# A change to a kernel

A Trainium2 kernel in raw Bass for eight cores. Each change is traced through the code before it is run; then its result is given, and at the end why.

## The inputs

From the reference program:

~~~python
kernel_name = 'mk_cond_seq_d4_seqx_r4_31fcd0'
~~~

The reference program's inputs, by name, type and shape, before any split over the cores:

~~~text
x: float32 [16, 256, 256]
cond_2048: float32 [16, 512]
mask_BxSx1_fk1: float32 [16, 256, 1]
mask_BxS_ff1: float32 [16, 256]
mask_BxS_ik0: int32 [16, 256]
L0_cond_ln_w: float32 [256]
L0_cond_ln_b: float32 [256]
L0_cond_Wq: float32 [256, 256]
L0_cond_bq: float32 [256]
L0_cond_Wk: float32 [256, 256]
L0_cond_bk: float32 [256]
L0_cond_Wv: float32 [256, 256]
L0_cond_bv: float32 [256]
L0_cond_W_emb: float32 [512, 512]
L0_cond_b_emb: float32 [512]
L0_cond_ln2_w: float32 [256]
L0_cond_ln2_b: float32 [256]
L0_cond_W_out: float32 [256, 256]
L0_cond_b_out: float32 [256]
L1_cond_norm_w: float32 [256]
L1_cond_norm_b: float32 [256]
L1_cond_q_w: float32 [256, 256]
L1_cond_q_b: float32 [256]
L1_cond_k_w: float32 [256, 256]
L1_cond_k_b: float32 [256]
L1_cond_v_w: float32 [256, 256]
L1_cond_v_b: float32 [256]
L1_cond_emb_w: float32 [512, 512]
L1_cond_emb_b: float32 [512]
L1_cond_sb_norm_w: float32 [256]
L1_cond_sb_norm_b: float32 [256]
L1_cond_out_w: float32 [256, 256]
L1_cond_out_b: float32 [256]
L2_cond_norm_scale: float32 [256]
L2_cond_norm_bias: float32 [256]
L2_cond_Wq: float32 [256, 256]
L2_cond_bq: float32 [256]
L2_cond_Wk: float32 [256, 256]
L2_cond_bk: float32 [256]
L2_cond_Wv: float32 [256, 256]
L2_cond_bv: float32 [256]
L2_cond_film_emb_W: float32 [512, 512]
L2_cond_film_emb_b: float32 [512]
L2_cond_film_norm_scale: float32 [256]
L2_cond_film_norm_bias: float32 [256]
L2_cond_film_out_W: float32 [256, 256]
L2_cond_film_out_b: float32 [256]
L3_cond_ln_g: float32 [256]
L3_cond_ln_b: float32 [256]
L3_cond_ada_w: float32 [768, 512]
L3_cond_ada_b: float32 [768]
L3_cond_in_proj_w: float32 [1024, 256]
L3_cond_conv_w: float32 [512, 4]
L3_cond_conv_b: float32 [512]
L3_cond_x_proj_w: float32 [96, 512]
L3_cond_dt_proj_w: float32 [512, 64]
L3_cond_dt_proj_b: float32 [512]
L3_cond_A_log: float32 [512, 16]
L3_cond_D_param: float32 [512]
L3_cond_out_proj_w: float32 [256, 512]
~~~

## The kernel

This version passes the check below. Parts that the changes do not touch are left out, as marked.

~~~python
from contextlib import ExitStack
import numpy as np
import concourse.bass as bass
from concourse import mybir
F32 = mybir.dt.float32
BF16 = mybir.dt.bfloat16
I32 = mybir.dt.int32
ALU = mybir.AluOpType
ACT = mybir.ActivationFunctionType
AX = mybir.AxisListType
P = 128
CORES = 8
B, T, D = 2, 256, 256
# ... lines 14 to 19 left out
LANES = range(B)
# ... lines 21 to 28 left out
SH = HEADS[1]
DH = D // SH
HG = 4
GROUPS_OF_HEADS = SH // HG
HEAD_ROWS = P // HG
MAX_ROW, MASK_ROW = DH, DH + 1
PADDED = GROUPS_OF_HEADS * P
VW = 32
VECTORS = tuple((f"{n}{l}", FT) for l in range(3) for n in ("ln_w", "ln_b")) \
    + (("bk0", FT), ("bk2", FT), ("bq1", GROUPS_OF_HEADS), ("bk1", GROUPS_OF_HEADS)) \
# ... lines 39 to 44 left out
    def __init__(self, sem, per=1):
        self.sem, self.per = sem, per
    def nth(self, step, n):
        return step * self.per + n
def wait(eng, signal, step, n=1):
    eng.wait_ge(signal.sem, signal.nth(step, n))
# ... lines 51 to 61 left out
class Persistent:
    def __init__(self, nc, ctx):
        def sb(name, shape, dt=F32):
            return ctx.enter_context(nc.sbuf_tensor(name, shape, dt))
# ... lines 66 to 85 left out
def attention_layers(nc, a, keep):
    used = []
    with ExitStack() as ctx:
        def sb(name, shape, dt=F32):
            return ctx.enter_context(nc.sbuf_tensor(name, shape, dt))
# ... lines 91 to 104 left out
        keep2_raw = sb("keep2_raw", [P, B * TT], I32)
        keep2 = sb("keep2", [P, B * TT])
        keep_row = [col["keep0"], col["keep1"], keep2[:]]
# ... lines 108 to 123 left out
        k_feats = lanes("k_feats", [P, FT, T])
        k_negmax = lanes("k_negmax", [P, FT])
        k_sum = lanes("k_sum", [P, FT])
        k_rows = lanes("k_rows", [P, TT, D])
        q_rows = lanes("q_rows", [P, TT, D])
        q_max = lanes("q_max", [P, TT * max(HEADS)])
        q_rsum = lanes("q_rsum", [P, TT * max(HEADS)])
        q_feats = lanes("q_feats", [P, FT, T])
        v_rows = lanes("v_rows", [P, TT, D])
        v_bias = lanes("v_bias", [P, TT, D])
        att = lanes("att", [P, FT, P])
        y = lanes("y", [P, TT, D])
        mask_pad = lanes("mask_pad", [P, T])
        k_pad = lanes("k_pad", [P, GROUPS_OF_HEADS, T])
        q_pad = lanes("q_pad", [P, GROUPS_OF_HEADS, T])
        negmax = lanes("negmax", [P, TT, GROUPS_OF_HEADS, P])
        flat = [t[:].rearrange(pattern) for t, pattern in
                ((emb_w[0], "p k n -> p (k n)"), (w[0], "p k m n -> p (k m n)"), (emb_w[1], "p k n -> p (k n)"))]
        warm = sb("warm", [P, TT])
        v_heads = lanes("v_heads", [P, TT, SH, VW])
        probs = [t[:, at:at + HG * T].rearrange("p (h s t) -> p h s t", h=HG // 2, s=TT)
                 for t, at in ((flat[0], HG * T), (flat[1], HG * T), (flat[2], 0), (flat[2], HG * T))]
        y_heads = [flat[p][:, 0:HG * T].rearrange("p (g t) -> p g t", t=T) for p in LANES]
        y_rsum = lanes("y_rsum", [P, TT * SH])
        bank_a = [ctx.enter_context(nc.psum_tensor(f"bank_a_{p}", [P, 1024], F32)) for p in LANES]
        bank_b = [ctx.enter_context(nc.psum_tensor(f"bank_b_{p}", [P, 1024], F32)) for p in LANES]
        banks = [bank_a, bank_b]
        def upper(bank):
            return bank[:, 512:1024]
        emb_bank = [upper(bank) for bank in (bank_b[1], bank_a[0], bank_b[1], bank_a[0])]
        emb_ps = [upper(bank)[:, 0:2 * FT * B].rearrange("p (m b) -> p m b", b=B)
# ... lines 155 to 166 stand in the diff
            return bank[:, 0:TT * D].rearrange("p (t f) -> p t f", t=TT)
        def by_group(bank):
            return bank[:].rearrange("p (g t) -> p g t", g=GROUPS_OF_HEADS)
        def by_pair(bank):
            return bank[:].rearrange("p (h s t) -> p h s t", h=HG // 2, s=TT)
        h_turn = [[by_feat(bank_a[1]), by_feat(upper(bank_a[1]))] if l == 1 else [by_feat(bank_a[p]) for p in LANES]
                  for l in range(3)]
        h_out = [[by_row(bank_b[0]), by_row(upper(bank_b[0]))] if l == 1 else [by_row(bank_b[p]) for p in LANES]
                 for l in range(3)]
        def by_head(rows_tile, heads):
            return rows_tile.rearrange("p t (h e) -> p (t h) e", h=heads)
        def x_lane(p):
            return x[:, p * TT:(p + 1) * TT, :]
        x_in = [sem(f"x_in{p}") for p in LANES]
        vec_in, cond_in, mask_in = sem("vec_in"), sem("cond_in"), [sem(f"mask_in{l}") for l in range(3)]
        w_in = [sem(f"w_in{l}") for l in range(3)]
        w0_in = [sem("w0_qk_in"), sem("w0_vo_in")]
        emb_in = [sem(f"emb_in{l}") for l in range(4)]
        gate_b_in = sem("gate_b_in")
        made, ident_made, filled, keep_made = sem("made"), sem("ident_made"), sem("filled"), sem("keep_made")
        eps_added = [sem(f"eps_added_{p}") for p in LANES]
        cond_ready, emb_rowed, emb_copied, emb_done, mod_step = (
            sem(n) for n in ("cond_ready", "emb_rowed", "emb_copied", "emb_done", "mod_step"))
        pad_made = signals("pad_made")
        gate_done, gate_ready, rate_step = (sem(n) for n in ("gate_done", "gate_ready", "rate_step"))
        N_FILLS = 3 * B
        x_stats, x_rstd, x_normed = signals("x_stats"), signals("x_rstd"), signals("x_normed")
        x_turned, feats_ready = signals("x_turned"), signals("feats_ready")
        v_done, v_read, v_ready = signals("v_done"), signals("v_read"), signals("v_ready")
        y_ready, y_stats, y_rstd, y_normed = signals("y_ready"), signals("y_stats"), signals("y_rstd"), signals("y_normed")
        h_turned, h_ready, out_done = signals("h_turned"), signals("h_ready"), signals("out_done")
# ... lines 198 to 208 left out
        key_done, key_ready, query_done, query_ready = (
            signals(n) for n in ("key_done", "key_ready", "query_done", "query_ready"))
        raw_done, max_ready = signals("raw_done"), signals("max_ready")
        max_turned, query_shifted = signals("max_turned"), signals("query_shifted")
        scores_done, exp_ready, pv_done = signals("scores_done"), signals("exp_ready"), signals("pv_done")
        yh_ready, yh_turned, y_inverted = signals("yh_ready"), signals("yh_turned"), signals("y_inverted")
# ... lines 215 to 231 left out
        MOD_STEPS = 5
# ... lines 233 to 252 left out
        def tensor_begin(pe, l):
            for p in LANES:
                wait(pe, x_normed[p], l)
                turn_rows(pe, by_feat(bank_a[p]), rows[p], x_turned[p])
# ... lines 257 to 262 left out
        def tensor_end(pe, l):
            for p in LANES:
                turn_normed_y(pe, l, p)
            if l == 0:
                stay_warm(pe, upper(bank_a[1]), ident, 4)
            for p in LANES:
                project_h(pe, l, p)
        def tensor_linear(pe, l):
            i, v_first = LINEAR_STEP[l], l == 2
            for p in LANES:
                wait(pe, feats_ready[p], l)
                project_feats(pe, bank_b[p], feats[p], w[l][:, :, K, :], k_done[p])
            for p in LANES:
                project_rows(pe, by_row(bank_a[p]), feats[p], w[l][:, :, Q, :], q_done[p])
            if l == 0:
                pe.wait_ge(w0_in[1], 16)
            else:
                pe.wait_ge(mod_step, 3 * MOD_STEPS)
            for p in LANES:
                project_rows(pe, by_row(upper(bank_a[p])), feats[p], w[l][:, :, V, :], v_done[p])
            if l == 0:
                embed_rows(pe, 0)
            for p in LANES:
                wait(pe, k_normed[p] if v_first else k_exp[p], 0 if v_first else i)
                for t in range(TT):
                    for f in range(FT):
                        last = pe.transpose(by_row(bank_b[p])[:, t, f * P:(f + 1) * P],
# ... lines 290 to 292 left out
            turn_rows(pe, by_feat(upper(bank_b[0])), q_rows[0], q_turned[0])
            att_w, att_x = (v_rows, k_rows) if v_first else (k_rows, v_rows)
            for p in LANES:
                wait(pe, v_ready[p], l)
                wait(pe, k_ready[p], i)
                for f in range(FT):
                    for t in range(TT):
                        last = pe.matmul(bank_a[p][:, f * P:(f + 1) * P], att_w[p][:, t, f * P:(f + 1) * P],
                                         att_x[p][:, t, f * P:(f + 1) * P], start=(t == 0), stop=(t == TT - 1))
                last.then_inc(att_done[p].sem, 1)
            wait(pe, q_exp[1], i)
            turn_rows(pe, by_feat(upper(bank_b[1])), q_rows[1], q_turned[1])
            for p in LANES:
                wait(pe, att_ready[p], i)
                wait(pe, q_ready[p], i)
                for t in range(TT):
                    for f in range(FT):
                        last = pe.matmul(by_row(bank_b[p])[:, t, f * P:(f + 1) * P], q_feats[p][:, f, t * P:(t + 1) * P],
                                         att[p][:, f, :], start=True, stop=True)
                last.then_inc(y_done[p].sem, 1)
            if l == 0:
                embed_columns(pe, 0)
            else:
                embed_rows(pe, 3)
                embed_columns(pe, 3)
                embed_gate(pe)
        PAIRS_OF_HEADS = SH // 2
        def project_padded(pe, p, target, n, done, halves):
            for g in range(2 * halves[0], 2 * halves[-1] + 2):
                for k in range(FT):
                    last = pe.matmul(by_group(target[p])[:, g, :], w_pad[:, k, 1 - n, g * P:(g + 1) * P], feats[p][:, k, :],
                                     start=(k == 0), stop=(k == FT - 1))
                if g % 2 == 1:
                    last.then_inc(done[p].sem, 1)
        def head_rows(tile, j, g):
            return tile[j * HEAD_ROWS:(j + 1) * HEAD_ROWS, g, :]
        def scores(pe, slots, left, right, g, done):
            for half in range(TT):
                for j in range(HG):
                    last = pe.matmul(by_pair(slots[j // 2])[:, j % 2, half, :],
# ... lines 333 to 347 stand in the diff
            if free > PAIRS_OF_HEADS:
                wait(pe, exp_ready[1], 0, free - PAIRS_OF_HEADS)
            elif free > 0:
                wait(pe, exp_ready[0], 0, free)
            scores(pe, [score_ring[(n + i) % len(score_ring)] for i in range(2)], k_pad[p], q_pad[p], g, scores_done[p])
        def turn_max(pe, p):
            wait(pe, max_ready[p], 0, PAIRS_OF_HEADS)
            for g in range(GROUPS_OF_HEADS):
                for half in range(TT):
                    last = pe.transpose(by_group(max_slot[p])[:, g, half * P:(half + 1) * P], negmax[p][:, half, g, :], ident[:])
            last.then_inc(max_turned[p].sem, 1)
        def weigh_values(pe, p, g):
            wait(pe, exp_ready[p], 0, 2 * g + 2)
            for half in range(TT):
                for j in range(HG):
                    last = pe.matmul(by_group(head_slot)[j * VW:(j + 1) * VW, g, :], v_heads[p][:, half, g * HG + j, :],
                                     probs[score_unit(p, 2 * g + j // 2) % len(probs)][:, j % 2, half, :],
                                     start=(half == 0), stop=(half == TT - 1))
            last.then_inc(pv_done[p].sem, 1)
        def turn_heads(pe, p):
            wait(pe, yh_ready[p], 0)
            for t in range(TT):
                for g in range(SH // HG):
                    last = pe.transpose(turn_slot[p][:, (t * 4 + g) * P:(t * 4 + g + 1) * P],
                                        y_heads[p][:, g, t * P:(t + 1) * P], ident[:])
            last.then_inc(yh_turned[p].sem, 1)
# ... lines 374 to 401 stand in the diff
            wait(pe, query_shifted[0], 0)
            wait(pe, max_ready[1], 0, PAIRS_OF_HEADS - 2)
            key_scores(pe, 0, 0)
            turn_max(pe, 1)
            for p in LANES:
                for g in range(GROUPS_OF_HEADS):
                    if g + 1 < GROUPS_OF_HEADS:
                        key_scores(pe, p, g + 1)
                    elif p == 0:
                        key_scores(pe, 1, 0)
                    if g == 0:
                        if p == 0:
                            wait(pe, query_shifted[1], 0)
                        else:
                            wait(pe, yh_ready[0], 0)
                    if p == 1 and g + 1 == GROUPS_OF_HEADS:
                        turn_heads(pe, 0)
                    weigh_values(pe, p, g)
            turn_heads(pe, 1)
            for p in LANES:
                turn_normed_y(pe, l, p)
                project_h(pe, l, p)
            embed_rows(pe, 2)
            embed_columns(pe, 2)
        def scalar_begin(act, l):
            for p in LANES:
                wait(act, x_turned[p], l)
                for f in range(FT):
                    last = act.activation(feats[p][:, f, :], by_feat(bank_a[p])[:, f, :], ACT.Identity,
                                          bias=col[f"ln_b{l}"][:, f:f + 1], scale=col[f"ln_w{l}"][:, f:f + 1])
                last.then_inc(feats_ready[p].sem, 1)
        def scalar_end(act, l):
            act.wait_ge(mod_step, MOD_STEPS * (l + 1))
# ... lines 435 to 440 left out
        def scalar_linear(act, l):
# ... lines 442 to 453 left out
            for p in LANES:
                wait(act, k_turned[p], i)
                act.activation(k_rows[p][:], by_row(bank_b[p]), ACT.Copy).then_inc(k_ready[p].sem, 1)
            wait(act, q_shifted[1], i)
            act.activation(q_rows[1][:], q_rows[1][:], ACT.Exp).then_inc(q_exp[1].sem, 1)
            for p in LANES:
                wait(act, q_turned[p], i)
                act.activation(q_feats[p][:], by_feat(upper(bank_b[p])), ACT.Copy).then_inc(q_ready[p].sem, 1)
            if l == 0:
                act.activation(keep.decay_rate[:], col["a_log"], ACT.Exp).then_inc(rate_step, 1)
            act.activation(warm[:], keep.eps[:], ACT.Silu)
        def copy_rows(act, l):
            act.wait_ge(emb_rowed, l + 1)
            last = act.activation(emb_rows[l][:, 0:2 * D], emb_bank[l], ACT.Copy)
            if l == 3:
                last = act.activation(emb_rows[l][:, 2 * D:3 * D], gate_bank[:, 0:D], ACT.Copy)
            last.then_inc(emb_copied, 1)
        def scalar_softmax(act):
            for p in LANES:
                for g in range(GROUPS_OF_HEADS):
                    wait(act, query_done[p], 0, g // 2 + 1)
                    act.activation(q_pad[p][:, g, :], by_group(query_slot[p])[:, g, :], ACT.Identity,
                                   bias=col["bq1"][:, g:g + 1]).then_inc(query_ready[p].sem, 1)
            act.activation(warm[:], keep.eps[:], ACT.Exp)
            for p in LANES:
                for u in range(PAIRS_OF_HEADS):
                    n = score_unit(p, u)
                    wait(act, scores_done[p], 0, u // 2 + 1)
                    if n >= PAIRS_OF_HEADS + len(probs):
                        wait(act, pv_done[1], 0, (u - len(probs)) // 2 + 1)
                    elif n >= len(probs):
# ... lines 485 to 490 stand in the diff
            n = MOD_STEPS * l
            dve.wait_ge(emb_done, l + 1)
            dve.tensor_tensor(emb[l][:], emb_ps[l], col[f"emb_b{l}"].unsqueeze(2).broadcast_to([P, 2 * FT, B]), ALU.add)\
               .then_inc(mod_step, 1)
            dve.wait_ge(mod_step, n + 1)
            dve.tensor_scalar(gain[l][:], emb[l][:, scale, :], 1.0, None, ALU.add).then_inc(mod_step, 1)
            dve.wait_ge(mod_step, n + 2)
            dve.tensor_tensor(keep.mod_scale[l][:], gain[l][:], col[f"mod_w{l}"].unsqueeze(2).broadcast_to([P, FT, B]),
                              ALU.mult).then_inc(mod_step, 1)
            dve.tensor_tensor(gain[l][:], gain[l][:], col[f"mod_b{l}"].unsqueeze(2).broadcast_to([P, FT, B]), ALU.mult)\
               .then_inc(mod_step, 1)
            dve.wait_ge(mod_step, n + 4)
            dve.tensor_tensor(keep.mod_shift[l][:], gain[l][:], emb[l][:, shift, :], ALU.add).then_inc(mod_step, 1)
        def row_stats(dve, p, source, done):
            for t in range(TT):
                dve.bn_stats(stats[p][:, t, :], source[:, t, :])
            dve.drain()
            for t in range(TT):
                last = dve.bn_aggr(mean_var[p][:, t, :], stats[p][:, t, :])
            last.then_inc(done.sem, 1)
        def row_norm(dve, p, l, source, rstd_done, done):
            wait(dve, rstd_done, l)
            for t in range(TT):
                last = dve.tensor_scalar(rows[p][:, t, :], source[:, t, :], mean_var[p][:, t, 0:1], rstd[p][:, t:t + 1],
                                         ALU.subtract, ALU.mult)
            last.then_inc(done.sem, 1)
        def gpsimd_bias(pool, l):
            for p in LANES:
                if l == 1 and p == 0:
                    wait(pool, key_ready[0], 0, 1)
                elif l == 2 and p == 0:
# ... lines 522 to 525 left out
                                   keep_row[l][:, p * TT:(p + 1) * TT].unsqueeze(2).broadcast_to([P, TT, D]), ALU.mult)\
                    .then_inc(bias_kept[p].sem, 1)
        def gpsimd_rstd(pool, l, after):
            for p in LANES:
                if after == "x":
                    row_rstd(pool, p, l, x_stats[p], x_rstd[p], 2 * l + 1)
                else:
                    row_rstd(pool, p, l, y_stats[p], y_rstd[p], 2 * l + 2)
        def row_rstd(pool, p, l, stats_done, done, nth):
            wait(pool, stats_done, l)
            pool.tensor_tensor(rstd[p][:], mean_var[p][:, :, 1], keep.eps[:], ALU.add).then_inc(eps_added[p], 1)
            pool.wait_ge(eps_added[p], nth)
            pool.tensor_tensor(rstd[p][:], rstd[p][:], keep.minus_half[:], ALU.pow).then_inc(done.sem, 1)
        def x_norms(dve, l):
            for p in LANES:
                row_norm(dve, p, l, x_lane(p), x_rstd[p], x_normed[p])
        def add_bias(dve, l):
            for p in LANES:
                dve.tensor_tensor(x_lane(p), x_lane(p), row[l]["b_out"].unsqueeze(1).broadcast_to([P, TT, D]), ALU.add)\
                   .then_inc(bias_added[p].sem, 1)
        def add_x(dve, l, p):
            wait(dve, out_done[p], l)
            wait(dve, bias_added[p], l)
            dve.tensor_tensor(x_lane(p), h_out[l][p], x_lane(p), ALU.add).then_inc(x_ready[p].sem, 1)
            if l < 2:
                wait(dve, x_ready[p], l)
                row_stats(dve, p, x_lane(p), x_stats[p])
        def vector_begin(dve):
            for p in LANES:
                dve.wait_ge(x_in[p], 16)
                row_stats(dve, p, x_lane(p), x_stats[p])
# ... lines 557 to 564 stand in the diff
                    row_norm(dve, p, l, y[p], y_rstd[p], y_normed[p])
            else:
                for p in LANES:
                    wait(dve, y_ready[p], l)
                    row_stats(dve, p, y[p], y_stats[p])
                for p in LANES:
                    row_norm(dve, p, l, y[p], y_rstd[p], y_normed[p])
                    if l == 0 and p == 0:
                        modulate(dve, 0)
            if l == 0:
                dve.wait_ge(rate_step, 1)
                dve.tensor_scalar(keep.decay_rate[:], keep.decay_rate[:], -1.0, None, ALU.mult).then_inc(rate_step, 1)
            if l == 2:
                modulate(dve, 3)
                dve.wait_ge(gate_done, 1)
                dve.wait_ge(gate_b_in, 16)
                dve.tensor_tensor(keep.gate[:], gate_ps, gate_b[:].unsqueeze(1).broadcast_to([P, B, D]), ALU.add)\
                   .then_inc(gate_ready, 1)
            if l != 1:
                add_bias(dve, l)
            add_x(dve, l, 0)
            add_x(dve, l, 1)
            if l < 2:
                x_norms(dve, l + 1)
        def vector_linear(dve, l):
            i, v_first, heads = LINEAR_STEP[l], l == 2, HEADS[l]
            dh = D // heads
# ... lines 592 to 597 stand in the diff
                    dve.tensor_scalar(mask_bias[p][:], key_mask[l][:, p, :], 1.0, 1e6, ALU.subtract, ALU.mult)\
                       .then_inc(mask_made[p].sem, 1)
                else:
                    dve.tensor_scalar(mask_bias[p][:], key_mask[l][:, p, :], 1.0, -1e30, ALU.is_equal, ALU.mult)\
                       .then_inc(mask_made[p].sem, 1)
            for p in LANES:
                wait(dve, k_done[p], i)
                wait(dve, mask_made[p], i)
                for f in range(FT):
                    last = dve.scalar_tensor_tensor(k_feats[p][:, f, :], by_feat(bank_b[p])[:, f, :],
                                                    col[f"bk{l}"][:, f:f + 1], mask_bias[p][:], ALU.add, ALU.add)
                last.then_inc(k_biased[p].sem, 1)
                wait(dve, k_biased[p], i)
                dve.tensor_reduce(k_negmax[p][:], k_feats[p][:], AX.X, ALU.max, negate=True).then_inc(k_masked[p].sem, 1)
            for p in LANES:
                wait(dve, q_done[p], i)
                dve.tensor_tensor(q_rows[p][:], by_row(bank_a[p]), row[l]["bq"].unsqueeze(1).broadcast_to([P, TT, D]),
                                  ALU.add).then_inc(q_read[p].sem, 1)
                wait(dve, q_read[p], i)
                dve.tensor_reduce(q_max[p][:, 0:n_q], by_head(q_rows[p][:], heads), AX.X, ALU.max)\
                   .then_inc(q_maxed[p].sem, 1)
                wait(dve, q_maxed[p], i)
                dve.tensor_tensor(by_head(q_rows[p][:], heads), by_head(q_rows[p][:], heads),
                                  q_max[p][:, 0:n_q].unsqueeze(2).broadcast_to([P, n_q, dh]), ALU.subtract)\
                   .then_inc(q_shifted[p].sem, 1)
                wait(dve, k_exp[p], i)
                dve.reciprocal(k_sum[p][:], k_sum[p][:]).then_inc(k_inverted[p].sem, 1)
                if v_first:
                    wait(dve, k_inverted[p], i)
                    for f in range(FT):
# ... lines 628 to 630 left out
            for p in LANES:
                wait(dve, v_done[p], l)
                wait(dve, bias_kept[p], l)
                for t in range(TT):
                    last = dve.scalar_tensor_tensor(v_rows[p][:, t, :], by_row(upper(bank_a[p]))[:, t, :],
# ... lines 636 to 638 left out
            for p in LANES:
                wait(dve, att_done[p], i)
                wait(dve, k_inverted[p], i)
                got = bank_a[p][:, 0:FT * P].rearrange("p (f e) -> p f e", e=P)
# ... lines 643 to 656 left out
            for p in LANES:
                wait(dve, y_done[p], i)
                wait(dve, q_inverted[p], i)
                dve.tensor_tensor(by_head(y[p][:], heads), by_head(by_row(bank_b[p]), heads),
                                  q_rsum[p][:, 0:n_q].unsqueeze(2).broadcast_to([P, n_q, dh]), ALU.mult)\
                   .then_inc(y_ready[p].sem, 1)
        def pad_key_mask(dve):
            dve.wait_ge(mask_in[1], 16 * B)
            for p in LANES:
                dve.tensor_scalar(mask_pad[p][:], mask_pad[p][:], 1.0, 1e6, ALU.subtract, ALU.mult).then_inc(pad_made[p].sem, 1)
        def vector_softmax(dve):
            l = 1
            def keys(p):
                wait(dve, pad_made[p], 0)
                for g in range(GROUPS_OF_HEADS):
                    wait(dve, key_done[p], 0, g // 2 + 1)
                    dve.scalar_tensor_tensor(k_pad[p][:, g, :], by_group(key_slot[p])[:, g, :], col["bk1"][:, g:g + 1],
                                             mask_pad[p][:], ALU.add, ALU.add).then_inc(key_ready[p].sem, 1)
            def maxima(p, g):
                wait(dve, raw_done[p], 0, g + 1)
                spots = negmax[p][:, :, g, :].rearrange("p s (j c) -> p j s c", c=HEAD_ROWS)[:, :, :, MAX_ROW]
                for i in range(2):
                    dve.tensor_reduce(spots[:, 2 * i:2 * i + 2, :], by_pair(raw_slot(p, 2 * g + i)), AX.X, ALU.max, negate=True)\
                       .then_inc(max_ready[p].sem, 1)
            def values(p):
                wait(dve, v_done[p], l)
                wait(dve, bias_kept[p], l)
                for t in range(TT):
                    last = dve.scalar_tensor_tensor(v_heads[p][:, t, :, 0:DH], by_row(value_slot[p])[:, t, :].rearrange("p (h e) -> p h e", e=DH),
                                                    keep_row[l][:, p * TT + t:p * TT + t + 1],
                                                    v_bias[p][:, t, :].rearrange("p (h e) -> p h e", e=DH), ALU.mult, ALU.add)
                last.then_inc(v_ready[p].sem, 1)
# ... lines 689 to 712 stand in the diff
            dve.reciprocal(y_rsum[p][:], got[:, :, DH:DH + 1].rearrange("p n e -> p (n e)")).then_inc(y_inverted[p].sem, 1)
            wait(dve, y_inverted[p], 0)
            dve.tensor_tensor(by_head(y[p][:], SH), got[:, :, 0:DH], y_rsum[p][:].unsqueeze(2)
                              .broadcast_to([P, TT * SH, DH]), ALU.mult).then_inc(y_ready[p].sem, 1)
        with nc.Block() as block:
            @block.sync
            def _(sp):
                for p in LANES:
                    sp.dma_start(x_lane(p), a["x"][p].rearrange("(t p) d -> p t d", p=P)).then_inc(x_in[p], 16)
                for first in (Q, V):
                    sp.dma_start(w[0][:, :, first:first + 2, :],
                                 a["w"][0][:, first:first + 2, :].rearrange("(k p) m n -> p k m n", p=P)).then_inc(w0_in[first // 2], 16)
                    if first == Q:
                        sp.dma_start(key_mask[0][:], a["mask"][0].partition_broadcast(P)).then_inc(mask_in[0], 16)
                        sp.dma_start(row_store[0][:], a["rows"][0].partition_broadcast(P)).then_inc(w_in[0], 16)
                sp.dma_start(emb_w[0][:], k_tiles(a["emb_w"][0])).then_inc(emb_in[0], 16)
                sp.dma_start(w_pad[:], a["w1_padded"].rearrange("(k p) m n -> p k m n", p=P)).then_inc(w_in[1], 16)
                sp.dma_start(w_vo[:], a["w1_vo"].rearrange("(k p) m n -> p k m n", p=P)).then_inc(w_in[1], 16)
                sp.dma_start(row_store[1][:], a["rows"][1].partition_broadcast(P)).then_inc(w_in[1], 16)
                for p in LANES:
                    sp.dma_start(mask_pad[p][:], a["mask"][1][p]).then_inc(mask_in[1], 16)
                for l in (1, 2, 3):
                    sp.dma_start(emb_w[l][:], k_tiles(a["emb_w"][l])).then_inc(emb_in[l], 16)
                sp.dma_start(gate_b[:], a["gate_b"].partition_broadcast(P)).then_inc(gate_b_in, 16)
                sp.dma_start(keep.out_w[:], k_tiles(a["out_w"])).then_inc(keep.mamba_w_in, 16)
                sp.dma_start(keep.in_w[:], k_tiles(a["in_w"])).then_inc(keep.mamba_w_in, 16)
                sp.dma_start(keep.x_w[:], k_tiles(a["x_w"])).then_inc(keep.mamba_w_in, 16)
                sp.dma_start(keep.dt_w[:], a["dt_w"]).then_inc(keep.mamba_w_in, 16)
                sp.dma_start(w[2][:], a["w"][2].rearrange("(k p) m n -> p k m n", p=P)).then_inc(w_in[2], 16)
                sp.dma_start(row_store[2][:], a["rows"][2].partition_broadcast(P)).then_inc(w_in[2], 16)
                sp.dma_start(key_mask[2][:], a["mask"][2].partition_broadcast(P)).then_inc(mask_in[2], 16)
                sp.dma_start(keep2_raw[:], a["keep2"]).then_inc(mask_in[2], 16)
            @block.gpsimd
            def _(pool):
# ... lines 747 to 752 left out
                pool.affine_select(out=ident[:], in_=ident[:], compare_op=ALU.not_equal, fill=1.0, base=0,
# ... lines 754 to 759 left out
                for j in range(KE):
                    make(pool.affine_select(out=pick[:], in_=pick[:], compare_op=ALU.not_equal, fill=1.0,
                                            base=-j * HEAD_ROWS, pattern=[[-1, B]], channel_multiplier=1))
                make(pool.tensor_copy(pick_wide[:], pick[:].unsqueeze(2).broadcast_to([P, B, P])))
                gpsimd_rstd(pool, 0, "x")
                for l in (0, 2):
                    dh = D // HEADS[l]
                    make(pool.memset(block_mask[l][:], 1.0))
                    view = block_mask[l][:].rearrange("p (h e) -> p h e", e=dh)
                    make(pool.affine_select(out=view, in_=view, compare_op=ALU.is_ge, fill=0.0, base=0,
                                            pattern=[[-dh, P // dh], [0, dh]], channel_multiplier=1))
                    make(pool.affine_select(out=view, in_=view, compare_op=ALU.is_ge, fill=0.0, base=dh - 1,
                                            pattern=[[dh, P // dh], [0, dh]], channel_multiplier=-1))
                pool.wait_ge(vec_in, 16)
                pool.wait_ge(w_in[0], 16)
                gpsimd_bias(pool, 0)
                wait(pool, bias_kept[B - 1], 0)
                for p in LANES:
                    for part, value in ((negmax[p][:], 0.0), (v_heads[p][:, :, :, DH + 1:VW], 0.0),
                                        (v_heads[p][:, :, :, DH:DH + 1], 1.0)):
                        pool.memset(part, value).then_inc(filled, 1)
                gpsimd_rstd(pool, 0, "y")
                gpsimd_rstd(pool, 1, "x")
                pool.wait_ge(w_in[1], 16 * 3)
                gpsimd_bias(pool, 1)
                for mask, width in ((keep.row_mask4, QUARTER), (keep.row_mask2, 2 * QUARTER)):
                    make(pool.memset(mask[:], 0.0))
                    for first in range(0, P, width):
                        make(pool.affine_select(out=mask[:], in_=mask[:], compare_op=ALU.not_equal, fill=1.0,
                                                base=-first, pattern=[[-1, width]], channel_multiplier=1))
                pool.wait_ge(vec_in, 16)
                pool.wait_ge(ident_made, 1)
                make(pool.tensor_tensor(keep.skip[:], ident[:].unsqueeze(1).broadcast_to([P, MT, P]),
                                        col["d"].unsqueeze(2).broadcast_to([P, MT, P]), ALU.mult))
                gpsimd_rstd(pool, 1, "y")
                pool.wait_ge(keep_made, 1)
                pool.wait_ge(w_in[2], 16 * 2)
                gpsimd_rstd(pool, 2, "x")
                gpsimd_bias(pool, 2)
                gpsimd_rstd(pool, 2, "y")
            @block.tensor
            def _(pe):
                pe.wait_ge(ident_made, 1)
                stay_warm(pe, upper(bank_b[0]), ident, 12)
                tensor_begin(pe, 0)
                pe.wait_ge(w0_in[0], 16)
                tensor_linear(pe, 0)
                tensor_end(pe, 0)
                pe.wait_ge(mod_step, MOD_STEPS)
                embed_rows(pe, 1)
                stay_warm(pe, bank_a[1], ident, 8)
                embed_columns(pe, 1)
                tensor_begin(pe, 1)
                pe.wait_ge(w_in[1], 16 * 3)
                tensor_softmax(pe)
                tensor_begin(pe, 2)
                pe.wait_ge(w_in[2], 16 * 2)
                tensor_linear(pe, 2)
                tensor_end(pe, 2)
            @block.scalar
            def _(act):
                act.dma_start(cond[:], k_tiles(a["cond_t"])).then_inc(cond_in, 16)
                act.dma_start(keep.vectors[:], a["vectors"]).then_inc(vec_in, 16)
                act.wait_ge(cond_in, 16)
                act.wait_ge(filled, KE)
                act.activation(cond_wide[:, :, 0:B], cond[:], ACT.Silu).then_inc(cond_ready, 1)
                act.wait_ge(vec_in, 16)
                scalar_begin(act, 0)
                scalar_linear(act, 0)
                scalar_end(act, 0)
                copy_rows(act, 1)
                scalar_begin(act, 1)
                scalar_softmax(act)
                scalar_end(act, 1)
                copy_rows(act, 2)
                scalar_begin(act, 2)
                scalar_linear(act, 2)
                copy_rows(act, 3)
                scalar_end(act, 2)
            @block.vector
            def _(dve):
                vector_begin(dve)
                dve.wait_ge(vec_in, 16)
                dve.wait_ge(w_in[0], 16)
                dve.wait_ge(made, 15)
# ... lines 845 to 853 stand in the diff
                dve.wait_ge(w_in[2], 16 * 2)
                vector_linear(dve, 2)
                vector_end(dve, 2)
                for p in LANES:
                    wait(dve, x_ready[p], 2)
    nc.all_engine_barrier()
    nc.clear_and_free_semaphores(used)
    nc.all_engine_barrier()
GROUPS = ((0, 4), (4, 2), (6, 4), (10, 2), (12, 4))
FOURS, TWOS = (0, 2, 4), (1, 3)
PAIRS = N // 2
LAG = 2
TAIL = 4
def mamba(nc, a, keep, out):
    l = 3
    ND, NH, NS = 4, 3, 3
    WHOLE_PAIRS = MT * PAIRS - TAIL // 2
    WHOLE = MT * N - TAIL
    with ExitStack() as ctx:
        def sb(name, shape, dt=F32):
            return ctx.enter_context(nc.sbuf_tensor(name, shape, dt))
        def ps(name, shape):
            return ctx.enter_context(nc.psum_tensor(name, shape, F32))
        def sem(name):
            return ctx.enter_context(nc.semaphore(name))
        col, ident, x = keep.col, keep.ident, keep.x
        stats = [sb(f"m_stats_{p}", [P, TT, 6]) for p in LANES]
        mean_var = [sb(f"m_mean_var_{p}", [P, TT, 2]) for p in LANES]
        rstd = [sb(f"m_rstd_{p}", [P, TT]) for p in LANES]
        rows = [sb(f"m_rows_{p}", [P, TT, D]) for p in LANES]
        feats = sb("m_feats", [P, FT, BT])
# ... lines 885 to 964 left out
        with nc.Block() as block:
# ... lines 966 to 1168 left out
            def _(act):
# ... lines 1170 to 1182 left out
                def copy_dtu(m):
                    act.wait_ge(dtu_turned, m + 1)
                    act.activation(dtu_t[m % 2][:].rearrange("p k d -> p (k d)"), front[:], ACT.Copy).then_inc(dtu_t_ready, 1)
                def copy_y(m):
                    act.wait_ge(y_added, min(PAIRS * (m + 1), WHOLE_PAIRS))
                    act.activation(y_rows[:], y_bank[:], ACT.Copy).then_inc(y_copied, 1)
# ... lines 1189 to 1211 left out
                act.activation(dt_rows[:], dbl_bank[0:RANK, :], ACT.Copy).then_inc(dbl_ready, 1)
                act.wait_ge(b_turned, 1)
                act.activation(b_t[:], b_bank, ACT.Copy).then_inc(b_ready, 1)
# ... lines 1215 to 1338 left out
def kernel(**inputs):
# ... lines 1340 to 1361 left out
    def padded(v):
        spread = np.zeros(v.shape[:-1] + (GROUPS_OF_HEADS, HG, HEAD_ROWS), v.dtype)
        spread[..., 0:DH] = v.reshape(v.shape[:-1] + (GROUPS_OF_HEADS, HG, DH))
        return spread.reshape(v.shape[:-1] + (PADDED,))
    pad_bias = {n: padded(layer[1][n]).reshape(GROUPS_OF_HEADS, HG, HEAD_ROWS) for n in ("bq", "bk")}
# ... lines 1367 to 1384 left out
    a = {
# ... lines 1386 to 1397 left out
        "keep2": tensor("keep2", split("mask_BxS_ik0", columns)),
# ... lines 1399 to 1406 left out
~~~

## The check

Each version is built for the chip and then run in the instruction-level simulator with its race detector on. The run must end, and the outputs must be finite and agree with the reference within bounds. A version can fail by a data race, a semaphore race, a deadlock, NaN or inf, wrong values, a read of memory that it has not written, or a refusal by the build. The simulator fills memory that was never written with NaN and refuses most reads of bytes that still belong to an earlier tile.

## Change 1, to the kernel above

~~~diff
--- before.py
+++ after.py
@@ -155,12 +155,12 @@
                   for bank in (bank_b[1], bank_b[1], bank_a[0], bank_b[1])]
         gate_bank = upper(bank_a[1])
         gate_ps = upper(bank_b[0]).rearrange("p (b d) -> p b d", b=B)
-        key_slot, query_slot = [bank_a[p] for p in LANES], [bank_b[p] for p in LANES]
-        value_slot = [bank_a[1], upper(bank_a[1])]
-        raw_ring = [(bank_a[0], bank_b[0]), (bank_a[1], bank_b[1], bank_a[0])]
-        score_ring = (bank_b[0], bank_a[0], bank_a[1])
-        max_slot = [bank_b[0], bank_b[1]]
-        head_slot, turn_slot = bank_b[1], [bank_a[0], bank_b[1]]
+        key_slot, query_slot = [bank_a[0], bank_b[0]], [bank_b[0], bank_b[0]]
+        value_slot = [bank_b[0], upper(bank_b[0])]
+        raw_ring = (bank_a[1], bank_b[1], bank_a[0])
+        score_ring = (bank_b[0], bank_b[1], bank_a[1])
+        max_slot = [bank_b[0], bank_a[0]]
+        head_slot, turn_slot = bank_a[0], [bank_b[1], bank_a[0]]
         def by_feat(bank):
             return bank[:, 0:FT * T].rearrange("p (f t) -> p f t", f=FT)
         def by_row(bank):
@@ -333,15 +333,17 @@
                                      head_rows(left, j, g)[:, half * P:(half + 1) * P], head_rows(right, j, g),
                                      start=True, stop=True)
             last.then_inc(done.sem, 1)
-        def raw_slot(p, u):
-            return raw_ring[p][u % len(raw_ring[p])]
-        def raw_scores(pe, p, g):
-            free = 2 * g + 2 - len(raw_ring[p])
-            if free > 0:
-                wait(pe, max_ready[p], 0, free)
-            scores(pe, [raw_slot(p, 2 * g + i) for i in range(2)], q_pad[p], k_pad[p], g, raw_done[p])
         def score_unit(p, u):
             return p * PAIRS_OF_HEADS + u
+        def raw_slot(p, u):
+            return raw_ring[score_unit(p, u) % len(raw_ring)]
+        def raw_scores(pe, p, g):
+            free = score_unit(p, 2 * g) + 2 - len(raw_ring)
+            if free > PAIRS_OF_HEADS:
+                wait(pe, max_ready[1], 0, free - PAIRS_OF_HEADS)
+            elif free > 0:
+                wait(pe, max_ready[0], 0, free)
+            scores(pe, [raw_slot(p, 2 * g + i) for i in range(2)], q_pad[p], k_pad[p], g, raw_done[p])
         def key_scores(pe, p, g):
             n = score_unit(p, 2 * g)
             free = n + 2 - len(score_ring)
@@ -374,28 +376,29 @@
         def tensor_softmax(pe):
             l = 1
             wait(pe, feats_ready[0], l)
-            project_padded(pe, 0, key_slot, 0, key_done, (0, 1))
-            project_padded(pe, 0, query_slot, 1, query_done, (0, 1))
+            project_padded(pe, 0, key_slot, 0, key_done, (0,))
+            project_padded(pe, 0, query_slot, 1, query_done, (0,))
+            project_padded(pe, 0, key_slot, 0, key_done, (1,))
             wait(pe, feats_ready[1], l)
-            project_padded(pe, 1, key_slot, 0, key_done, (0,))
+            pe.wait_ge(mod_step, 2 * MOD_STEPS)
+            wait(pe, key_ready[0], 0, 2)
+            wait(pe, query_ready[0], 0, 2)
+            raw_scores(pe, 0, 0)
+            project_padded(pe, 0, query_slot, 1, query_done, (1,))
             wait(pe, key_ready[0], 0, GROUPS_OF_HEADS)
+            raw_scores(pe, 0, 1)
             wait(pe, query_ready[0], 0, GROUPS_OF_HEADS)
-            raw_scores(pe, 0, 0)
-            project_padded(pe, 1, key_slot, 0, key_done, (1,))
-            pe.wait_ge(mod_step, 2 * MOD_STEPS)
-            project_padded(pe, 1, query_slot, 1, query_done, (0,))
-            raw_scores(pe, 0, 1)
-            project_padded(pe, 1, query_slot, 1, query_done, (1,))
+            project_padded(pe, 1, key_slot, 0, key_done, (0, 1))
             raw_scores(pe, 0, 2)
             wait(pe, key_ready[1], 0, GROUPS_OF_HEADS)
+            project_padded(pe, 1, query_slot, 1, query_done, (0, 1))
+            raw_scores(pe, 0, 3)
+            wait(pe, query_ready[1], 0, GROUPS_OF_HEADS)
             for p in LANES:
                 project_rows(pe, by_row(value_slot[p]), feats[p], w_vo[:, :, 0, :], v_done[p])
-                if p == 0:
-                    raw_scores(pe, 0, 3)
-            wait(pe, query_ready[1], 0, GROUPS_OF_HEADS)
+            raw_scores(pe, 1, 0)
             for p in LANES:
                 wait(pe, v_ready[p], l)
-            raw_scores(pe, 1, 0)
             turn_max(pe, 0)
             for g in range(1, GROUPS_OF_HEADS):
                 raw_scores(pe, 1, g)
@@ -485,6 +488,8 @@
                         wait(act, pv_done[0], 0, (n - len(probs)) // 2 + 1)
                     act.activation(probs[n % len(probs)], by_pair(score_ring[n % len(score_ring)]), ACT.Exp)\
                        .then_inc(exp_ready[p].sem, 1)
+            wait(act, pv_done[1], 0, GROUPS_OF_HEADS)
+            act.activation(y_heads[1], by_group(head_slot), ACT.Copy).then_inc(yh_ready[1].sem, 1)
             act.activation(warm[:], keep.eps[:], ACT.Silu)
         def modulate(dve, l):
             shift, scale = (slice(0, FT), slice(FT, 2 * FT)) if l == 3 else (slice(FT, 2 * FT), slice(0, FT))
@@ -557,8 +562,8 @@
             x_norms(dve, 0)
         def vector_end(dve, l):
             if l == 1:
+                copy_heads(dve)
                 for p in LANES:
-                    copy_heads(dve, p)
                     divide_heads(dve, p)
                     wait(dve, y_ready[p], l)
                     row_stats(dve, p, y[p], y_stats[p])
@@ -592,6 +597,8 @@
             n_q = TT * heads
             if l == 2:
                 modulate(dve, 2)
+                dve.wait_ge(mask_in[2], 16 * 2)
+                dve.tensor_scalar(keep2[:], keep2_raw[:], 1.0, None, ALU.not_equal).then_inc(keep_made, 1)
             dve.wait_ge(mask_in[l], 16)
             for p in LANES:
                 if l == 0:
@@ -689,24 +696,23 @@
             def shift_query(p):
                 wait(dve, max_turned[p], 0)
                 dve.tensor_tensor(q_pad[p][:], by_group(max_slot[p]), q_pad[p][:], ALU.add).then_inc(query_shifted[p].sem, 1)
-            modulate(dve, 1)
-            add_bias(dve, l)
             keys(0)
             maxima(0, 0)
+            maxima(0, 1)
             keys(1)
-            maxima(0, 1)
             maxima(0, 2)
+            maxima(0, 3)
             values(0)
-            maxima(0, 3)
             values(1)
             maxima(1, 0)
             shift_query(0)
             for g in range(1, GROUPS_OF_HEADS):
                 maxima(1, g)
             shift_query(1)
-        def copy_heads(dve, p):
-            wait(dve, pv_done[p], 0, GROUPS_OF_HEADS)
-            dve.tensor_copy(y_heads[p], by_group(head_slot)).then_inc(yh_ready[p].sem, 1)
+            add_bias(dve, l)
+        def copy_heads(dve):
+            wait(dve, pv_done[0], 0, GROUPS_OF_HEADS)
+            dve.tensor_copy(y_heads[0], by_group(head_slot)).then_inc(yh_ready[0].sem, 1)
         def divide_heads(dve, p):
             wait(dve, yh_turned[p], 0)
             got = turn_slot[p][:].rearrange("p (n e) -> p n e", e=VW)
@@ -845,9 +851,8 @@
                 vector_linear(dve, 0)
                 vector_end(dve, 0)
                 pad_key_mask(dve)
+                modulate(dve, 1)
                 dve.wait_ge(w_in[1], 16 * 3)
-                dve.wait_ge(mask_in[2], 16 * 2)
-                dve.tensor_scalar(keep2[:], keep2_raw[:], 1.0, None, ALU.not_equal).then_inc(keep_made, 1)
                 dve.wait_ge(filled, KE + N_FILLS)
                 vector_softmax(dve)
                 vector_end(dve, 1)
~~~

### Trace

1. The hunks, in the diff's order.
   - Slot tables: `key_slot` becomes a0, b0; `query_slot` b0, b0; `value_slot` the two halves of b0; `raw_ring` is one ring (a1, b1, a0) over both lanes; `score_ring` (b0, b1, a1); `max_slot` b0, a0; `head_slot` a0; `turn_slot` b1, a0.
   - `raw_slot`/`raw_scores`: index by `score_unit`, wait on `max_ready[0]` or `max_ready[1]`.
   - `tensor_softmax`: new issue order and waits.
   - `scalar_softmax`: ScalarE copies `head_slot` to `y_heads[1]`, incrementing `yh_ready[1]`.
   - `vector_end`: `copy_heads(dve)` is called once.
   - `vector_linear`: at l == 2, the `mask_in[2]` wait and the `keep2` write with `keep_made` arrive here.
   - `vector_softmax`: new order of maxima; `add_bias` moves last; `modulate(1)` leaves.
   - Vector block: `modulate(1)` goes in before `w_in[1]`; the `keep2` lines go out.

2. Sizes. `by_group` splits 1024 columns by T = 256, so there are 4 groups, 16 heads, DH = 16 and `PAIRS_OF_HEADS` = 8. Each tensor a0..b1 is 4 KiB per partition, two PSUM banks. Groups 0,1 lie in the first and 2,3 in the second.

3. Lane 0 projections. Keys g 0,1 go to a0's first bank, queries g 0,1 to b0's first, then keys g 2,3 to a0's second. Does VectorE's `keys(0)` collide with the third projection? It reads g 0,1 at `key_done[0]` = 1, in the other bank, and g 2,3 only at 2. The Trainium skill's PSUM page asks for guarding by bank × quadrant, and this does so. The second query half likewise writes b0's other bank.

4. First use of a1 and b1. `raw_scores(pe, 0, 0)` takes units 0,1, giving a1 and b1, with free = -1. a1's earlier reader is `scalar_begin`, covered by `feats_ready[1]`. upper(b1) holds `emb_ps[1]`, read by `modulate(1)`; `pe.wait_ge(mod_step, 2 * MOD_STEPS)` asks for 10, reached only after it. Can that wait block for ever? `modulate(1)` needs `emb_done` 2 from `embed_columns(pe, 1)`, issued before `tensor_softmax`. It closes.

5. Raw ring by hand.
   - (0,1): units 2,3 in a0, a1; `max_ready[0]` ≥ 1 frees unit 0 of a1; a0's keys are read by `key_ready[0]` ≥ 4.
   - (0,2): units 4,5 in b1, a0; free = 3 covers units 1 and 2.
   - (0,3): units 6,7 in a1, b1; free = 5 covers units 3 and 4.
   - (1,0): units 8,9 in a0, a1; free = 7 covers units 5 and 6.
   - (1,1): units 10,11 in b1, a0; free = 9 becomes `max_ready[1]` ≥ 1, unit 8. Unit 7 of b1 was covered by `turn_max(0)`, which waits for 8.
   - (1,3): units 14,15 in a0, a1; free 13 - 8 = 5 covers units 11 and 12.

   VectorE runs maxima(0,0), (0,1), keys(1), then (0,2), (0,3). TensorE's waits up to 3 are met before keys(1), and lane 1's keys are projected after `raw_scores(0,1)`. No cycle.

6. b0 has several tenants: lane 0 queries, lane 1 keys, lane 1 queries, values, lane 0 maxima. Each change follows `query_ready[0]` 4, `key_ready[1]` 4, `query_ready[1]` 4, both `v_ready`, then `query_shifted[0]`. Every reader is fenced before the next writer.

7. Score ring. `key_scores(0,0)` takes b0, b1. The last raw unit in b1 is 13, lane 1's sixth, and `max_ready[1]` ≥ 6 is waited. (0,1) takes a1, b0 after `turn_max(1)` has waited for 8 maxima and `exp_ready[0]` ≥ 1. At the lane change, units 8,9 in a1, b0 wait for `exp_ready[0]` ≥ 7, covering units 5 and 6. The last, units 14,15 in a1, b0, wait for `exp_ready[1]` ≥ 5, covering units 11 and 12.

8. Heads. `head_slot` a0 held lane 1's maxima; `wait(pe, query_shifted[1], 0)` precedes the first `weigh_values`. Lane 1 reuses a0 after `yh_ready[0]`. `turn_heads(pe, 0)` writes b1, whose last scores are unit 13; is that read? `weigh_values(1,2)` waited for `exp_ready[1]` ≥ 6, so yes. ScalarE's copy of a0 waits for `pv_done[1]` = 4, and `turn_heads(pe, 1)` overwrites a0 only after `yh_ready[1]`. ScalarE may read PSUM and write SBUF, so the operands are legal. `h_turn` in a1 and `h_out` in b0 follow the last exponentials through `weigh_values(1,3)`, which waits for 8.

9. The moved `add_bias(dve, 1)` still precedes `add_x(dve, 1, p)`, which waits for `bias_added`. Only VectorE touches `x_lane` here in the printed lines.

10. The moved `keep2` write. Its data wait, `dve.wait_ge(mask_in[2], 16 * 2)`, counts both DMAs on that semaphore in full, so the source has landed. Who waits for `keep_made`? GpSimd, in unchanged lines:
    `gpsimd_rstd(pool, 1, "y")`, `pool.wait_ge(keep_made, 1)`, `pool.wait_ge(w_in[2], 16 * 2)`, `gpsimd_rstd(pool, 2, "x")`.
    So layer 2's x rstd is issued only once `keep_made` is 1.

11. When does VectorE reach the increment? Its stream is `vector_softmax(dve)`, `vector_end(dve, 1)`, `dve.wait_ge(w_in[2], 16 * 2)`, `vector_linear(dve, 2)`. The increment sits inside the last call, after `modulate(dve, 2)`. But `vector_end(dve, 1)` ends with `if l < 2: x_norms(dve, l + 1)`, that is `x_norms(dve, 2)`. There `row_norm` does `wait(dve, rstd_done, l)` with `x_rstd[0]` and l = 2, so value 2·1 + 1 = 3.

12. Can `x_rstd[0]` reach 3 otherwise? `row_rstd` increments it once per `gpsimd_rstd(pool, l, "x")`. Layers 0 and 1 give 2; the third is the call behind `pool.wait_ge(keep_made, 1)`. VectorE waits for `x_rstd[0]` = 3, GpSimd waits for `keep_made` = 1, and that increment is later in VectorE's own stream. The Trainium skill's overview says each engine has its own instruction stream and program counter and meets the others only through semaphores, so a blocked wait is not stepped over. The old place, before `vector_softmax`, came ahead of `x_norms(dve, 2)`; the new one comes after it. The printed lines contain no other increment of `keep_made`.

13. Could GpSimd be held earlier instead? Its `gpsimd_rstd(pool, 1, "y")` needs `y_stats` from `vector_end(dve, 1)`, which runs freely up to `x_norms`. It therefore reaches the `keep_made` wait and stays there. TensorE then stops in `tensor_begin(pe, 2)` on `x_normed[0]`.

14. Weighing. The PSUM reassignment closes in steps 3 to 8, so no race is found ahead of the stop. The cycle of steps 10 to 12 depends on no timing and is met on every schedule at the start of layer 2's normalisation. The forecast is a deadlock between VectorE and GpSimd over `keep_made` and `x_rstd[0]`.

Verdict before the run: it deadlocks (chance of passing: 2 in 100).

### Result

The version deadlocked.

~~~text
DeadlockException: Deadlock detected!
simulate(): machine quiescent with 5 timeline(s) still parked — deadlock:
  Core 0: DVE waits for PL, PL waits for DVE.
  Core 0: DVE is stuck at I-1255 (EventSemaphore, just before kernel.py:519): x_rstd_0 (Sem137) is 2 and must be >= 3. PL I-203 (TensorTensor, kernel.py:543) would add 1, but comes 5 instructions after I-198, where PL is stuck.
  Core 0: PL is stuck at I-198 (EventSemaphore, just before kernel.py:541): keep_made (Sem122) is 0 and must be >= 1. DVE I-1272 (TensorScalarPtr, kernel.py:601) would add 1, but comes 17 instructions after I-1255, where DVE is stuck.
  Core 0: PE is stuck at I-720 (EventSemaphore, just before kernel.py:218): x_normed_0 (Sem139) is 2 and must be >= 3. DVE I-1257 (TensorScalarPtr, kernel.py:519) would add 1, but comes 2 instructions after I-1255, where DVE is stuck.
  Core 0: SP is stuck at I-1390 (EventSemaphore, just after kernel.py:750): barrier_Pool_Activation_PE_DVE_SP_release (Sem97) is 0 and must be >= 1. PL I-1393 (EventSemaphore) would add 4, but comes 26 instructions after I-198, where PL is stuck; 4 more instructions would add to it.
  Core 0: ACT is stuck at I-964 (EventSemaphore, just before kernel.py:433): x_turned_0 (Sem141) is 2 and must be >= 3. PE I-724 (Matmult, kernel.py:218) would add 1, but comes 4 instructions after I-720, where PE is stuck.
~~~

## Trying a fix

Steps 10 to 12 found this cycle: DVE at I-1255 needs x_rstd_0 3, with 2 present; PL at I-198 needs keep_made 1, which DVE adds only at I-1272. With GpSimd's order left as it is, the increment must precede `x_norms(dve, 2)`; after `vector_softmax(dve)` keeps it off the softmax's front.

~~~diff
--- before.py
+++ after.py
@@ -598,6 +598,4 @@
             if l == 2:
                 modulate(dve, 2)
-                dve.wait_ge(mask_in[2], 16 * 2)
-                dve.tensor_scalar(keep2[:], keep2_raw[:], 1.0, None, ALU.not_equal).then_inc(keep_made, 1)
             dve.wait_ge(mask_in[l], 16)
             for p in LANES:
@@ -856,4 +854,6 @@
                 dve.wait_ge(filled, KE + N_FILLS)
                 vector_softmax(dve)
+                dve.wait_ge(mask_in[2], 16 * 2)
+                dve.tensor_scalar(keep2[:], keep2_raw[:], 1.0, None, ALU.not_equal).then_inc(keep_made, 1)
                 vector_end(dve, 1)
                 dve.wait_ge(w_in[2], 16 * 2)
~~~

`keep_made` now rises before `vector_end(dve, 1)`, so GpSimd can raise `x_rstd[0]` to 3. The wait for 32 still covers both mask transfers and still precedes layer 2's wait for 16. VectorE's later `keep2` read follows `bias_kept`, which GpSimd raises after `keep_made`. The remaining risk is a layer 2 bank conflict that the stop hid; `y_normed`, `x_normed` and `mod_step` appear to fence the new tenants. Chance of passing: 91 in 100.

The patched version passed the check.

The run confirms that the moved write ends the deadlock and that no later fault stops the check; the patched version was not run on a chip. The patch cures the fault. It gives up the change's place for the write in layer 2, and the `mask_in[2]` wait now holds `copy_heads(dve)` too. By the same reasoning, a place just before `x_norms(dve, l + 1)` at l == 1 would also end the cycle; that was not run. The forecast's `keep2` read in `vector_linear` rests on left-out lines.

## Why change 1 failed

The deciding rule comes from the code's program order together with the Trainium skill's overview page: an engine does not step over a blocked wait, so an increment cannot stand behind a wait that itself needs that increment. Before the change, the `keep2` write ahead of `vector_softmax(dve)` protected these lines.

A chip would be harmed too: the skill's page on debugging hangs lists an unsatisfiable set of semaphore waits as a cause of a hang (not run).

The trace in hindsight. The forecast was right, by the right cause. Steps 10 to 12 decided it, and the stop of TensorE that step 13 foresaw is in the message.

The slot recounts in steps 5 and 7 hold: free is 1, 3, 5, 7, 9, 11, 13 for the raw ring. The run reached layer 2's normalisation, so no wait in `tensor_softmax` blocked, and the PSUM reassignment raised no complaint before the stop. The patched version keeps it and passes. Step 9 spoke only for the printed lines, as it said.

To carry over. When an increment is moved later in one engine's stream, find every wait on that semaphore, list what the waiting engine issues after it, and check that the moved engine needs none of that, directly or through another engine, before it reaches the new place.
